# A change to a kernel

A Trainium2 kernel in raw Bass. Each change is traced through the code before it is run; then its result is given, and at the end why.

## The inputs

From the reference program:

~~~python
kernel_name = 'mk_adaln_ffn_d1_seqx_r4_ede8f9'
_drawn_inputs = setup_inputs
def setup_inputs(seed: int=0):
    np.random.seed(seed)
    _w = jnp.asarray
    def _rec_inputs():
        import jax
        import jax.numpy as jnp
        _rk = jax.random.key(seed)
        x = -0.000125 + 0.9999 * jax.random.normal(jax.random.fold_in(_rk, 1), (32, 256, 256), jnp.float32)
        _lenS = 256 - jax.random.randint(jax.random.fold_in(_rk, 7), (32,), 0, max(1, 256 // 4) + 1, jnp.int32)
        _lenS2 = 256 - jax.random.randint(jax.random.fold_in(_rk, 8), (32,), 0, max(1, 256 // 4) + 1, jnp.int32)
        cond_1024 = 0.00513981 + 1.0024 * jax.random.normal(jax.random.fold_in(_rk, 11), (32, 256), jnp.float32)
        return (x, cond_1024)
    x, cond_1024 = _rec_inputs()
    def _L0_cond_setup():
        import jax, jax.numpy as jnp
        import numpy as np
        IN_FEATURES = 256
        OUT_FEATURES = 256
        BATCH = 32
        SEQ = 256
        EPS = 1e-08
        key = jax.random.key(seed)
        k1, k2, k3 = jax.random.split(key, 3)
        Efou = jax.random.normal(k1, (BATCH, SEQ, IN_FEATURES), dtype=jnp.float32)
        y = jax.random.normal(k2, (BATCH, IN_FEATURES), dtype=jnp.float32)
        weight = jax.random.normal(k3, (IN_FEATURES, OUT_FEATURES), dtype=jnp.float32)
        return {'Efou': Efou, 'y': y, 'weight': weight}
    _L0_cond_all = _L0_cond_setup()
    _L0_cond_in = {k: v for k, v in _L0_cond_all.items() if k in ('weight',)}
    del _L0_cond_all
    def _L0_ffn_setup():
        import jax, jax.numpy as jnp
        import numpy as np
        B, S, D = (4, 512, 256)
        EXP = 4
        H = EXP * D
        E = 8
        TOP_K = 2
        key = jax.random.key(seed)
        ks = jax.random.split(key, 8)
        scale1 = 1.0 / np.sqrt(D)
        scale2 = 1.0 / np.sqrt(H)
        x = jax.random.normal(ks[0], (B, S, D), dtype=jnp.float32)
        W1 = jax.random.uniform(ks[1], (E, D, H), jnp.float32, -scale1, scale1)
        b1 = jax.random.uniform(ks[2], (E, H), jnp.float32, -scale1, scale1)
        W2 = jax.random.uniform(ks[3], (E, H, D), jnp.float32, -scale2, scale2)
        b2 = jax.random.uniform(ks[4], (E, D), jnp.float32, -scale2, scale2)
        Wr = jax.random.uniform(ks[5], (D, E), jnp.float32, -scale1, scale1)
        br = jax.random.uniform(ks[6], (E,), jnp.float32, -scale1, scale1)
        return {'input_emb': x, 'W1': W1, 'b1': b1, 'W2': W2, 'b2': b2, 'Wr': Wr, 'br': br}
    _L0_ffn_all = _L0_ffn_setup()
    _L0_ffn_in = {k: v for k, v in _L0_ffn_all.items() if k in ('W1', 'b1', 'W2', 'b2', 'Wr', 'br')}
    del _L0_ffn_all
    return {'x': x, 'cond_1024': cond_1024, 'L0_cond_weight': _L0_cond_in['weight'], 'L0_ffn_W1': _L0_ffn_in['W1'], 'L0_ffn_b1': _L0_ffn_in['b1'], 'L0_ffn_W2': _L0_ffn_in['W2'], 'L0_ffn_b2': _L0_ffn_in['b2'], 'L0_ffn_Wr': _L0_ffn_in['Wr'], 'L0_ffn_br': _L0_ffn_in['br']}
def setup_inputs(seed=0):
    import zlib
    import numpy as np
    out = dict(_drawn_inputs(seed))
    spreads = {}
    factors = {'L0_ffn_b1': 5.447, 'L0_ffn_b2': 4.419}
    for name, (base, spread) in spreads.items():
        noise = np.random.default_rng([zlib.crc32(name.encode()), seed]).standard_normal(out[name].shape)
        drawn = base * np.exp(spread * noise) if base else spread * noise
        out[name] = jnp.asarray(drawn.astype(out[name].dtype))
    for name, factor in factors.items():
        out[name] = (out[name] * factor).astype(out[name].dtype)
    return out
~~~

## The kernel

This version passes the check below. Parts that the changes do not touch are left out, as marked.

~~~python
import concourse.bass as bass
from concourse import mybir
from contextlib import ExitStack
def bass_adaln_moe_ffn(
    nc: bass.Bass,
    x: bass.AP,
    xT: bass.AP,
    condT: bass.AP,
    w: bass.AP,
    wT: bass.AP,
    wr: bass.AP,
    br: bass.AP,
    experts: bass.AP,
    b1: bass.AP,
    b2: bass.AP,
    slot_weight: bass.AP,
    out: bass.AP,
):
    f32 = mybir.dt.float32
    f32r = mybir.dt.float32r
    bf16 = mybir.dt.bfloat16
    i32 = mybir.dt.int32
    ALU = mybir.AluOpType
    ACT = mybir.ActivationFunctionType
    AX = mybir.AxisListType
    ds = bass.ds
    P = 128
    T, D = x.shape
    DC = D // P
    B = condT.shape[2]
    S = T // B
    ST = S // P
    NT = T // P
    E = br.shape[0]
    HC = b1.shape[2]
    NQ = experts.shape[1]
    CQ = HC // NQ
    QW = experts.shape[3]
    W1Q = DC * CQ * P
    TOPK = 2
    Q = (out.shape[0] - T) // P
    TB = Q * P
    MAXB = (TOPK * T + E * (TB - 1)) // TB
    NSC = MAXB * Q
    NJ = -(-T // TB)
    ZW = D + E
    EPS = 1e-8
    LAG = 2
    NHP = 2
    NHX = 4
    U = 8
    XG = 2
    NX = 4
    GT = U * ST
    NG = NT // GT
    NR = 21
    JW = 2 * E * 2
    TG = P // JW
    NTG = NT // TG
    HOT = 4
    INIT = 8
    z_rows = nc.dram_tensor("z_rows", (T + TB, ZW), f32, kind="Internal").ap()
    d_rows = nc.dram_tensor("d_rows", (B, ZW), f32, kind="Internal").ap()
    ctx = ExitStack()
    with ctx:
        def sb(name, shape, dt, stack=ctx):
            return stack.enter_context(nc.sbuf_tensor(name, shape, dt))
        def sem(name):
            return ctx.enter_context(nc.semaphore(name))
# ... lines 70 to 76 left out
        b2_all = sb("b2_all", [P, E, D], f32)
        ident = sb("ident", [P, P], f32)
        zero = sb("zero", [P, ZW], f32)
        raw = [sb(f"raw{k}", [P, QW], f32) for k in range(NQ)]
        cond_sb = sb("cond_sb", [P, DC, B], f32)
        ys = sb("ys", [P, DC, B], f32)
        ys2 = sb("ys2", [P, DC, B], f32)
        w_sb = sb("w_sb", [P, DC, D], f32)
        wT_sb = sb("wT_sb", [P, DC, D], f32)
        w2_sb = sb("w2_sb", [P, DC, D], f32)
        wr_sb = sb("wr_sb", [P, DC, E], f32)
        v = sb("v", [P, DC, B], f32)
        root = sb("root", [P, DC, B], f32)
        exp_tables = sb("exp_tables", [P, 1], f32)
        rough = sb("rough", [P, DC, B], f32)
        fix = sb("fix", [P, DC, B], f32)
        dT = sb("dT", [P, DC, B], f32)
        dwr = sb("dwr", [P, DC, B, E], f32)
        m_all = sb("m_all", [P, 2, DC, B * E], f32r)
        d_sb = sb("d_sb", [B, ZW], f32)
        br_rep = sb("br_rep", [P, E], f32)
        logit = sb("logit", [P, GT, E], f32)
        tie = sb("tie", [P, GT, E], f32)
        top = sb("top", [P, GT], f32)
        inv = sb("inv", [P, GT], f32)
        prob = sb("prob", [P, NT, E], f32)
        first = sb("first", [P, NT, E], f32)
        second = sb("second", [P, NT, E], f32)
        kept = sb("kept", [P, GT, E], f32)
        prefer = sb("prefer", [P, E], f32)
        chosen = sb("chosen", [P, E, NT], bf16)
        before = sb("before", [P, P], bf16)
# ... lines 109 to 131 left out
        z_all = sb("z_all", [P, NT, ZW], f32)
        stage_a = ExitStack()
        d_rep = sb("d_rep", [P, B, ZW], f32, stage_a)
        x_buf = sb("x_buf", [P, U // XG, DC, XG * S], f32, stage_a)
        x_s = [sb(f"x_s{u}", [P, DC, S], f32, stage_a) for u in range(2)]
        x_hi = [sb(f"x_hi{u}", [P, DC, S], f32r, stage_a) for u in range(NX)]
        x_lo = [sb(f"x_lo{u}", [P, DC, S], f32r, stage_a) for u in range(NX)]
        w_m = [sb(f"w_m{u}", [P, 2, DC, ZW], f32r, stage_a) for u in range(2)]
# ... lines 140 to 149 left out
        rank = sb("rank", [P, NT, E], f32, stage_r)
        mine = [sb(f"mine{k}", [P, NT, E], f32, stage_r) for k in range(TOPK)]
        hot = sb("hot", [P, TOPK, NT, 2, E, 2], bf16, stage_r)
# ... lines 153 to 168 left out
        psum = ctx.enter_context(nc.psum_tensor("psum", [P, 8, 512], f32))
        bank = [psum[:, i, :] for i in range(8)]
        d_ps, dr_ps = bank[0], bank[1]
        m_ps = [bank[2 + c] for c in range(DC)]
        z_ps = [psum[:, 4 + ST * u:4 + ST * (u + 1), 0:ZW] for u in range(2)]
        rank_ps, total_ps, table_ps, col_ps = bank[0], bank[1], bank[2], bank[3]
        BG = 512 // P
        part_ps = [bank[4 + i] for i in range(NTG // BG)]
# ... lines 177 to 190 left out
        s_drow = sem("s_drow")
        s_dst = sem("s_dst")
        s_drep = [sem(f"s_drep{g}") for g in range(NG)]
# ... lines 194 to 196 left out
        s_xhi = sem("s_xhi")
        s_xlo = sem("s_xlo")
        s_wm = sem("s_wm")
        s_zps = sem("s_zps")
        s_z = sem("s_z")
        s_route = sem("s_route")
        s_exp = sem("s_exp")
        s_chosen = sem("s_chosen")
        s_routed = sem("s_routed")
        s_zst = sem("s_zst")
        s_init = sem("s_init")
        s_rank = sem("s_rank")
        s_place = sem("s_place")
# ... lines 210 to 226 left out
        s_idxg = sem("s_idxg")
# ... lines 228 to 242 left out
        N_CONST = 17
        N_INPUTS = 4
        N_BIAS = 4
        N_BLOCKS = 4
        def blocks_of(eng):
            eng.wait_ge(s_blocks, N_BLOCKS)
            return eng.value_load(n_blocks[0:1, 0:1], min_val=2, max_val=MAXB)
        def last_of(eng):
            return eng.value_load(n_blocks[0:1, 1:2], min_val=1, max_val=MAXB - 1)
        def expert_of(eng, b):
            return eng.value_load(block_expert[0:1, ds(b, 1)], min_val=0, max_val=E - 1)
        block = ctx.enter_context(nc.Block())
        @block.sync
        def _(sp):
            sp.dma_start(cond_sb[:], condT).then_inc(s_in, 16)
            sp.dma_start(w_sb[:], w.rearrange("(c p) o -> p c o", p=P)).then_inc(s_in, 16)
            sp.dma_start(wT_sb[:], wT.rearrange("(c p) i -> p c i", p=P)).then_inc(s_in, 16)
            sp.dma_start(wr_sb[:], wr.rearrange("(c p) e -> p c e", p=P)).then_inc(s_in, 16)
            for g in range(U // XG):
                sp.dma_start(x_buf[:, g], xT[:, :, g * XG * S:(g + 1) * XG * S]).then_inc(s_x[g], 16)
            def copy_x(i):
                rows = T // INIT
                sp.dma_start(out[ds(i * rows, rows), :], x[ds(i * rows, rows), :]).then_inc(s_init, 16)
            def store_z(g):
                sp.wait_ge(s_routed, g + 1)
                sp.dma_start(z_rows[ds(g * GT * P, GT * P), :].rearrange("(n p) z -> p n z", p=P),
                             z_all[:, ds(g * GT, GT), :]).then_inc(s_zst, 16)
            def load_weights(e, k):
                sp.dma_start(raw[k][:], experts[e, k]).then_inc(s_raw[k], 16)
            def load_x(i):
                for g in range(U // XG):
                    sp.wait_ge(s_xs, ((i - 1) * U + (g + 1) * XG) * DC)
                    sp.dma_start(x_buf[:, g], xT[:, :, ds((i * U + g * XG) * S, XG * S)]).then_inc(s_x[g], 16)
            copy_x(0)
            sp.dma_start(br_rep[:], br.rearrange("(a e) -> a e", a=1).to_broadcast([P, E])).then_inc(s_bias, 16)
            sp.dma_start(weight_j[:], slot_weight).then_inc(s_bias, 16)
            sp.wait_ge(s_drow, 2)
            sp.dma_start(d_rows, d_sb[:]).then_inc(s_dst, 16)
            sp.wait_ge(s_dst, 16)
            def load_d(g):
                sp.dma_start(d_rep[:, g * U:(g + 1) * U, :].rearrange("p b z -> p (b z)"),
                             d_rows[g * U:(g + 1) * U, :].rearrange("(a b) z -> a (b z)", a=1)
                             .to_broadcast([P, U * ZW])).then_inc(s_drep[g], 16)
            for g in range(2):
                load_d(g)
# ... lines 288 to 318 left out
        def _(pool):
# ... lines 320 to 332 left out
            pool.affine_select(out=before[:], in_=before[:], compare_op=ALU.is_ge, fill=1.0, base=0,
                               pattern=[[-1, P]], channel_multiplier=1).then_inc(s_const, 1)
            pool.iota(prefer[:], pattern=[[-1, E]], base=E, channel_multiplier=0, **exact).then_inc(s_const, 1)
            pool.iota(steps[:], pattern=[[TB, NJ]], base=0, channel_multiplier=0, **exact).then_inc(s_const, 1)
            pool.iota(blocks[:], pattern=[[1, MAXB + 1]], base=0, channel_multiplier=0, **exact).then_inc(s_const, 1)
# ... lines 338 to 344 left out
                pool.dma_start(out[T + q * P:T + (q + 1) * P, :], zero[:, 0:D]).then_inc(s_put, 16)
            def x_lo_of(u, b):
                pool.wait_ge(s_xhi, b + 1)
                pool.tensor_tensor(out=x_lo[u % NX][:], in0=x_s[u % 2][:], in1=x_hi[u % NX][:].bitcast(f32),
                                   op=ALU.subtract).then_inc(s_xlo, 1)
            def router_columns(u, b, fresh):
                if not fresh:
                    pool.wait_ge(s_zps, b - 1)
                pool.tensor_copy(w_m[u % 2][:, :, :, D:ZW], m_all[:, :, :, ds(b * E, E)]).then_inc(s_wm, 1)
            pool.wait_ge(s_w, 6 * DC)
            for u in range(U):
# ... lines 356 to 362 left out
            for g in range(NTG):
                pool.tensor_scalar(col_hot[:, g, :], iota_col[:], col_j[:, g:g + 1], weight_j[:, g:g + 1],
                                   ALU.is_equal, ALU.mult).then_inc(s_colhot, 1)
            n = blocks_of(pool)
            pool.wait_ge(s_idx, 2)
            def gather(b, copied, count, constant):
                pool.tensor_copy(idx_get[:], idx_all[:, ds(b * Q, Q)]).then_inc(copied, 1)
                pool.wait_ge(*constant)
                pool.wait_ge(copied, count)
                for q in range(Q):
                    pool.indirect_dma_start(
                        out=z_row[:, q, :], out_offset=None, in_=z_rows,
                        in_offset=bass.IndirectOffsetOnAxis(ap=idx_get[:, q:q + 1], axis=0)).then_inc(s_get, 16)
            def row_free(b):
                pool.wait_ge(s_zt, b + 1)
                pool.wait_ge(s_rnext, b + 1)
            def scatter_add(b):
                pool.tensor_copy(idx_put[:], idx_all[:, ds(b * Q, Q)]).then_inc(s_idxp, 1)
                pool.wait_ge(s_init, INIT * 16)
                pool.wait_ge(s_idxp, b + 1)
                for q in range(Q):
                    pool.indirect_dma_start(
                        out=out, out_offset=bass.IndirectOffsetOnAxis(ap=idx_put[:, q:q + 1], axis=0),
                        in_=y[:, q, :], in_offset=None, compute_op=ALU.add).then_inc(s_put, 16)
            rows_stored = (s_zst, (NG + Q) * 16)
            gather(0, s_idxg0, 1, rows_stored)
            row_free(0)
            gather(1, s_idxg0, 2, rows_stored)
            with pool.Fori(1, n) as b:
                row_free(b)
                gather(b + 1, s_idxg, b, (s_routed, NG))
                pool.wait_ge(s_y, b * Q)
                pool.wait_ge(s_put, b * (16 * Q))
                scatter_add(b - 1)
# ... lines 397 to 404 left out
        def _(act):
            act.wait_ge(s_v, 1)
            act.activation(root[:], v[:], ACT.Sqrt).then_inc(s_root, 1)
            act.activation(exp_tables[:], v[:, 0, 0:1], ACT.Exp).then_inc(s_tables, 1)
            def x_hi_of(u, i, b):
                if u % XG == 0:
                    act.wait_ge(s_x[u // XG], (i + 1) * 16)
                for c in range(DC):
                    act.activation(x_s[u % 2][:, c, :], x_buf[:, u // XG, c, (u % XG) * S:(u % XG + 1) * S],
                                   ACT.Copy, scale=ys[:, c, ds(b, 1)]).then_inc(s_xs, 1)
                act.wait_ge(s_xs, (b + 1) * DC)
                act.activation(x_hi[u % NX][:], x_s[u % 2][:], ACT.Copy).then_inc(s_xhi, 1)
            def softmax_exp(g):
                act.wait_ge(s_route, g * NR + 3)
                act.activation(prob[:, ds(g * GT, GT), :], logit[:], ACT.Exp).then_inc(s_exp, 1)
            act.wait_ge(s_ys, 1)
            for u in range(U):
                if u >= NX:
                    act.wait_ge(s_zps, u - NX + 1)
                if u >= 2:
                    act.wait_ge(s_xlo, u - 1)
                x_hi_of(u, 0, u)
            with act.Fori(1, NG) as i:
                for u in range(U):
                    act.wait_ge(s_zps, i * U + u - NX + 1)
                    act.wait_ge(s_xlo, i * U + u - 1)
                    x_hi_of(u, i, i * U + u)
                    if u == 5:
                        softmax_exp(i - 1)
            softmax_exp(NG - 1)
            for k in range(TOPK):
                act.wait_ge(s_hot, 2 * (k + 1))
                act.activation(hot[:, k, :, 1], hot[:, k, :, 0], ACT.Copy, scale=row_no[:, 0:1]).then_inc(s_hot2, 1)
            act.wait_ge(s_colps, 1)
            act.activation(col_j[:], col_ps[:, 0:NTG], ACT.Copy).then_inc(s_colj, 1)
            for i in range(NTG // BG):
                act.wait_ge(s_part, (i + 1) * BG)
                act.activation(partial[:, i * 512:(i + 1) * 512], part_ps[i], ACT.Copy).then_inc(s_psb, 1)
            n = blocks_of(act)
            act.wait_ge(s_bias, N_BIAS * 16)
            def weights_hi(b, k, e, fresh):
                act.wait_ge(s_raw[k], e * 16 + 16)
                if not fresh:
                    act.wait_ge(s_h2, (b - 1) * HC + (k + 1) * CQ)
                act.activation(w_hi[k][:], raw[k][:], ACT.Copy).then_inc(s_whi, 1)
            def z_hi_of(b, fresh):
                act.wait_ge(s_zt, b + 1)
                if not fresh:
                    act.wait_ge(s_h1, b * HC)
                for c in range(DC):
                    act.activation(z_hi[:, c, :], zt_ps[c][:, 0:TB], ACT.Copy).then_inc(s_zhi, 1)
# ... lines 456 to 486 left out
        def _(dve):
            done = {}
            def step(ins, s):
                done[s.name] = done.get(s.name, 0) + 1
                ins.then_inc(s, 1)
                dve.wait_ge(s, done[s.name])
# ... lines 493 to 512 left out
            dve.tensor_tensor(out=dwr[:], in0=dT[:].unsqueeze(3).to_broadcast([P, DC, B, E]),
                              in1=wr_sb[:].unsqueeze(2).to_broadcast([P, DC, B, E]), op=ALU.mult).then_inc(s_d, 1)
            dve.wait_ge(s_dr, 1)
            dve.wait_ge(s_const, N_CONST)
            for c in range(DC):
                dve.tensor_copy(d_sb[:, c * P:(c + 1) * P], dr_ps[0:B, c * P:(c + 1) * P]).then_inc(s_drow, 1)
            dve.wait_ge(s_m, 1)
            for c in range(DC):
                dve.tensor_copy(m_all[:, 0, c, :], m_ps[c][:, 0:B * E]).then_inc(s_w, 1)
            dve.wait_ge(s_w, 5 * DC)
            for c in range(DC):
                dve.tensor_tensor(out=m_all[:, 1, c, :], in0=m_ps[c][:, 0:B * E],
                                  in1=m_all[:, 0, c, :].bitcast(f32), op=ALU.subtract).then_inc(s_w, 1)
            dve.wait_ge(s_w, 6 * DC)
            def z_of(u, b):
                dve.wait_ge(s_zps, b + 1)
                dve.tensor_tensor(out=z_all[:, ds(b * ST, ST), :], in0=z_ps[u % 2],
                                  in1=d_rep[:, ds(b, 1), :].to_broadcast([P, ST, ZW]), op=ALU.mult).then_inc(s_z, 1)
            def over_e(a):
                return a[:].unsqueeze(2).to_broadcast([P, GT, E])
            def route(u, g):
                tiles = ds(g * GT, GT)
                p_g, first_g, second_g = prob[:, tiles, :], first[:, tiles, :], second[:, tiles, :]
                prefer_g = prefer[:].unsqueeze(1).to_broadcast([P, GT, E])
                def step(n, ins):
                    ins.then_inc(s_route, 1)
                    dve.wait_ge(s_route, g * NR + n)
                if u == 0:
                    dve.wait_ge(s_z, (g + 1) * U)
                    step(1, dve.tensor_tensor(out=logit[:], in0=z_all[:, tiles, D:ZW],
                                              in1=br_rep[:].unsqueeze(1).to_broadcast([P, GT, E]), op=ALU.add))
                    step(2, dve.tensor_reduce(top[:], logit[:], AX.X, ALU.max))
                    step(3, dve.tensor_tensor(out=logit[:], in0=logit[:], in1=over_e(top), op=ALU.subtract))
                if u == 3:
                    dve.wait_ge(s_exp, g + 1)
                    step(4, dve.tensor_reduce(top[:], p_g, AX.X, ALU.add))
                    step(5, dve.reciprocal(inv[:], top[:]))
                    step(6, dve.tensor_tensor(out=p_g, in0=p_g, in1=over_e(inv), op=ALU.mult))
                if u == 4:
                    step(7, dve.tensor_reduce(top[:], p_g, AX.X, ALU.max))
                    step(8, dve.tensor_tensor(out=tie[:], in0=p_g, in1=over_e(top), op=ALU.is_equal))
                    step(9, dve.tensor_tensor(out=tie[:], in0=tie[:], in1=prefer_g, op=ALU.mult))
                    step(10, dve.tensor_reduce(top[:], tie[:], AX.X, ALU.max))
                if u == 5:
                    step(11, dve.tensor_tensor(out=first_g, in0=tie[:], in1=over_e(top), op=ALU.is_equal))
                    step(12, dve.scalar_tensor_tensor(out=logit[:], in0=first_g, scalar=-4.0, in1=p_g,
                                                      op0=ALU.mult, op1=ALU.add))
                    step(13, dve.tensor_reduce(top[:], logit[:], AX.X, ALU.max))
                    step(14, dve.tensor_tensor(out=tie[:], in0=logit[:], in1=over_e(top), op=ALU.is_equal))
                if u == 6:
                    step(15, dve.tensor_tensor(out=tie[:], in0=tie[:], in1=prefer_g, op=ALU.mult))
                    step(16, dve.tensor_reduce(top[:], tie[:], AX.X, ALU.max))
                    step(17, dve.tensor_tensor(out=second_g, in0=tie[:], in1=over_e(top), op=ALU.is_equal))
                    step(18, dve.tensor_tensor(out=tie[:], in0=first_g, in1=second_g, op=ALU.add))
                    dve.tensor_copy(chosen[:, :, tiles].rearrange("p e n -> p n e"), tie[:]).then_inc(s_chosen, 1)
                if u == 7:
                    step(19, dve.tensor_tensor(out=kept[:], in0=p_g, in1=tie[:], op=ALU.mult))
                    step(20, dve.tensor_reduce(top[:], kept[:], AX.X, ALU.add))
                    step(21, dve.reciprocal(inv[:], top[:]))
                    dve.tensor_tensor(out=z_all[:, tiles, D:ZW], in0=kept[:], in1=over_e(inv),
                                      op=ALU.mult).then_inc(s_routed, 1)
            dve.wait_ge(s_drep[0], 16)
            for u in range(U):
                z_of(u, u)
            dve.wait_ge(s_bias, 2 * 16)
            dve.wait_ge(s_drep[1], 16)
            for u in range(U):
                z_of(u, U + u)
                route(u, 0)
            for g in range(2, NG):
                dve.wait_ge(s_drep[g], 16)
            with dve.Fori(2, NG) as i:
                for u in range(U):
                    z_of(u, i * U + u)
                    route(u, i - 1)
            for u in range(U):
                route(u, NG - 1)
            def e_major(a):
                return a[:, 0:E * NT].rearrange("p (e n) -> p e n", e=E)
            def by_tile(a):
                return a[:, 0:E * NT].rearrange("p (e n) -> p n e", e=E)
            dve.wait_ge(s_zps, NT // ST)
            step(dve.memset(seen[:, 0:1], 0.0), s_place)
            dve.wait_ge(s_rank, 2)
# ... lines 597 to 602 left out
            dve.tensor_single_scalar(col_i[:], seen_i[:], P.bit_length() - 1,
                                     op=ALU.logical_shift_right).then_inc(s_place, 1)
            done[s_place.name] += 1
            step(dve.tensor_tensor(out=rank[:], in0=by_tile(rank_ps),
                                   in1=by_tile(rest_i), op=ALU.add), s_place)
            for k, best in enumerate((first, second)):
                step(dve.tensor_tensor(out=mine[k][:], in0=best[:], in1=rank[:], op=ALU.mult), s_place)
                step(dve.tensor_reduce(place[:, k, :], mine[k][:], AX.X, ALU.add), s_place)
            step(dve.tensor_scalar(over[:], place[:], float(P), None, ALU.is_ge), s_place)
            step(dve.scalar_tensor_tensor(out=row[:], in0=over[:], scalar=-float(P), in1=place[:],
                                          op0=ALU.mult, op1=ALU.add), s_place)
            for k, best in enumerate((first, second)):
                dve.tensor_tensor(out=hot[:, k, :, 0, :, 1], in0=best[:],
                                  in1=over[:, k, :].unsqueeze(2).to_broadcast([P, NT, E]), op=ALU.mult).then_inc(s_hot, 1)
                dve.wait_ge(s_hot, 2 * k + 1)
                dve.tensor_tensor(out=hot[:, k, :, 0, :, 0], in0=best[:], in1=hot[:, k, :, 0, :, 1],
                                  op=ALU.subtract).then_inc(s_hot, 1)
            step(dve.tensor_tensor(out=count_e[:], in0=seen[:, 1:E * NT + 1].rearrange("p (e n) -> p e n", e=E)[:, :, NT - 1],
                                   in1=start_e, op=ALU.subtract), s_place)
# ... lines 622 to 626 left out
            dve.tensor_copy(n_blocks[:, 0:1], nb_end[:, E - 1:E]).then_inc(s_blocks, 1)
            dve.tensor_scalar(n_blocks[:, 1:2], nb_end[:, E - 1:E], -1.0, None, ALU.add).then_inc(s_blocks, 1)
            step(dve.tensor_tensor(out=past[:], in0=blocks[:].unsqueeze(2).to_broadcast([P, MAXB + 1, E]),
                                   in1=nb_end[:].unsqueeze(1).to_broadcast([P, MAXB + 1, E]), op=ALU.is_ge), s_place)
            step(dve.tensor_reduce(ended[:], past[:], AX.X, ALU.add), s_place)
            dve.tensor_scalar(block_expert[:], ended[:], float(E - 1), None, ALU.min).then_inc(s_blocks, 1)
            for k in range(NQ):
                dve.memset(began[:, k:k + 1], 0.0).then_inc(s_wlo, 1)
# ... lines 635 to 655 left out
            def weights_lo(b, k):
                dve.wait_ge(s_whi, b * NQ + k + 1)
                dve.tensor_tensor(out=w_lo[k][:], in0=raw[k][:], in1=w_hi[k][:].bitcast(f32),
                                  op=ALU.subtract).then_inc(s_wlo, 1)
            def z_lo_of(b):
                for c in range(DC):
                    dve.wait_ge(s_zhi, b * DC + c + 1)
                    dve.tensor_tensor(out=z_lo[:, c, :], in0=zt_ps[c][:, 0:TB], in1=z_hi[:, c, :].bitcast(f32),
                                      op=ALU.subtract).then_inc(s_zlo, 1)
            def take_weights(b, fresh):
                e = expert_of(dve, b)
                dve.wait_ge(s_get, (b + 1) * (16 * Q))
                if not fresh:
                    dve.wait_ge(s_rcur, b)
                dve.tensor_copy(r_next[:], z_row[:, :, ds(e + D, 1)].rearrange("p q a -> p (q a)")).then_inc(s_rnext, 1)
            def y_of(b):
                dve.wait_ge(s_h2, (b + 1) * HC)
                dve.wait_ge(s_b2r, (b + 1) * Q)
                dve.wait_ge(s_put, (b + 1) * (16 * Q))
                for q in range(Q):
                    dve.scalar_tensor_tensor(out=y[:, q, :], in0=y_ps[q][:, 0:D], scalar=r_cur[:, q:q + 1],
                                             in1=b2_r[:, q, :], op0=ALU.mult, op1=ALU.add).then_inc(s_y, 1)
            def weights_of_block(b, fresh):
                dve.wait_ge(s_rnext, b + 1)
                if not fresh:
                    dve.wait_ge(s_y, b * Q)
                dve.tensor_copy(r_cur[:], r_next[:]).then_inc(s_rcur, 1)
# ... lines 683 to 714 left out
        def _(pe):
            pe.wait_ge(s_ys, 3)
            for oc in range(DC):
                for c in range(DC):
                    ins = pe.matmul(d_ps[:, oc * B:(oc + 1) * B], w2_sb[:, c, oc * P:(oc + 1) * P], ys2[:, c, :],
                                    start=(c == 0), stop=(c == DC - 1))
            ins.then_inc(s_sum, 1)
            pe.wait_ge(s_d, 5)
            pe.wait_ge(s_const, N_CONST)
            for c in range(DC):
                ins = pe.transpose(dr_ps[0:B, c * P:(c + 1) * P], dT[:, c, :], ident[:])
            ins.then_inc(s_dr, 1)
            pe.wait_ge(s_d, 6)
            for ic in range(DC):
                for c in range(DC):
                    ins = pe.matmul(m_ps[ic][:, 0:B * E], wT_sb[:, c, ic * P:(ic + 1) * P],
                                    dwr[:, c, :, :].rearrange("p b e -> p (b e)"), start=(c == 0), stop=(c == DC - 1))
            ins.then_inc(s_m, 1)
            def project(u, b):
                pe.wait_ge(s_xlo, b + 1)
                pe.wait_ge(s_wm, b + 1)
                for j in range(ST):
                    t = slice(j * P, (j + 1) * P)
                    for c in range(DC):
                        zp = z_ps[u % 2][:, j, :]
                        pe.matmul(zp, x_hi[u % NX][:, c, t], w_m[u % 2][:, 0, c, :], start=(c == 0), stop=False)
                        pe.matmul(zp, x_hi[u % NX][:, c, t], w_m[u % 2][:, 1, c, :], start=False, stop=False)
                        ins = pe.matmul(zp, x_lo[u % NX][:, c, t], w_m[u % 2][:, 0, c, :], start=False,
                                        stop=(c == DC - 1))
                ins.then_inc(s_zps, 1)
            pe.wait_ge(s_w, 6 * DC)
            for u in range(U):
                if u >= 2:
                    pe.wait_ge(s_z, u - 1)
                project(u, u)
            with pe.Fori(1, NG) as i:
                for u in range(U):
                    pe.wait_ge(s_z, i * U + u - 1)
                    project(u, i * U + u)
            pe.wait_ge(s_chosen, NG)
            chosen_all = chosen[:].rearrange("p e n -> p (e n)")
            pe.matmul(rank_ps[:, 0:NT * E], before[:], chosen_all, start=True, stop=True).then_inc(s_rank, 1)
            pe.matmul(total_ps[:, 0:NT * E], ones_bf[:], chosen_all, start=True, stop=True).then_inc(s_rank, 1)
            pe.wait_ge(s_colof, 4)
            for g in range(NTG):
                ins = pe.matmul(col_ps[:, g:g + 1],
                                col_of[:, g * TG:(g + 1) * TG].rearrange("p t s e o -> p (t s e o)"),
                                ident_bf[:, 0:1], start=True, stop=True)
            ins.then_inc(s_colps, 1)
            pe.wait_ge(s_hot2, TOPK)
            for g in range(NTG):
# ... lines 766 to 780 left out
            def transpose_z(b):
                pe.wait_ge(s_get, (b + 1) * (16 * Q))
                for c in range(DC):
                    for q in range(Q):
                        ins = pe.transpose(zt_ps[c][:, q * P:(q + 1) * P], z_row[:, q, c * P:(c + 1) * P], ident[:])
                ins.then_inc(s_zt, 1)
            def w1(part, c, dc):
                o = dc * CQ * P + (c % CQ) * P
                return part[c // CQ][:, o:o + P]
            def w2(part, c):
                o = W1Q + (c % CQ) * D
                return part[c // CQ][:, o:o + D]
# ... lines 793 to 805 left out
            def second_product(b, c, fresh):
                pe.wait_ge(s_hlo, b * HC + c + 1)
                if c == 0 and not fresh:
                    pe.wait_ge(s_y, b * Q)
                for q in range(Q):
                    hi = h_hi[c % NHX][:, q * P:(q + 1) * P]
                    lo = h_lo[c % NHX][:, q * P:(q + 1) * P]
                    yp = y_ps[q][:, 0:D]
                    pe.matmul(yp, hi, w2(w_hi, c), start=(c == 0), stop=False)
                    pe.matmul(yp, hi, w2(w_lo, c), start=False, stop=False)
                    ins = pe.matmul(yp, lo, w2(w_hi, c), start=False, stop=(c == HC - 1))
                ins.then_inc(s_h2, 1)
            def block_of_pe(b, fresh):
                for c in range(HC):
                    if c == HC - 1:
                        transpose_z(b + 1)
                    first_product(b, c, fresh)
                    if c >= LAG:
                        second_product(b, c - LAG, fresh)
                for c in range(HC - LAG, HC):
                    second_product(b, c, fresh)
# ... lines 827 to 830 left out
def kernel(**inputs):
# ... lines 832 to 835 left out
    P = 128
    Q = 3
    a = {k: _np.asarray(v) for k, v in inputs.items()}
    x = a["x"]
    B, S, D = x.shape
    w = a["L0_cond_weight"]
    W1, W2 = a["L0_ffn_W1"], a["L0_ffn_W2"]
    E, _, H = W1.shape
    HC, DC, NQ = H // P, D // P, 4
# ... lines 845 to 858 left out
    NT = B * S // P
    JW = 4 * E
# ... lines 861 to 865 left out
    args = [nc.dram_tensor(k, v.shape, _mybir.dt.from_np(v.dtype), kind="ExternalInput").ap()
            for k, v in arrays.items()]
    out = nc.dram_tensor("out", (B * S + Q * P, D), _mybir.dt.from_np(x.dtype), kind="ExternalOutput").ap()
# ... lines 869 to 872 left out
~~~

## The check

Each version is built for the chip and then run in the instruction-level simulator with its race detector on. The run must end, and the outputs must be finite and agree with the reference within bounds. A version can fail by a data race, a semaphore race, a deadlock, NaN or inf, wrong values, a read of memory that it has not written, or a refusal by the build. The simulator fills memory that was never written with NaN and refuses most reads of bytes that still belong to an earlier tile. The race detector takes semaphore waits and drains, with what follows from them, as order. Queue order serves between TensorE's matmuls and transposes, except in the row-tile case below; on another engine it does not order a compute instruction's write after an earlier compute instruction's read, whatever the distance. It also counts as data races, when nothing orders them, two engines on one PSUM bank and 32-partition quadrant, reads included; two matmuls from different row tiles of one tiling mode into one bank and quadrant; and two Pool instructions in which different Q7 cores both read or both write the same 16 partitions, the cores being counted from each operand's start partition. A wait on an engine's compute instruction covers its earlier compute instructions. Most reads of SBUF or PSUM bytes last written under another tensor's name are refused, padding included.

## Change 1, to the kernel above

~~~diff
--- before.py
+++ after.py
@@ -50,10 +50,12 @@
     NHX = 4
     U = 8
     XG = 2
+    NS = 4
     NX = 4
     GT = U * ST
     NG = NT // GT
-    NR = 21
+    N_BEST = 10
+    N_NEXT = 12
     JW = 2 * E * 2
     TG = P // JW
     NTG = NT // TG
@@ -77,13 +79,16 @@
         b2_all = sb("b2_all", [P, E, D], f32)
         ident = sb("ident", [P, P], f32)
         zero = sb("zero", [P, ZW], f32)
+        start = ExitStack()
+        w_sb = sb("w_sb", [P, DC, D], f32, start)
+        wT_sb = sb("wT_sb", [P, DC, D], f32, start)
+        w2_sb = sb("w2_sb", [P, DC, D], f32, start)
+        dwr = sb("dwr", [P, DC, B, E], f32, start)
+        start.close()
         raw = [sb(f"raw{k}", [P, QW], f32) for k in range(NQ)]
         cond_sb = sb("cond_sb", [P, DC, B], f32)
         ys = sb("ys", [P, DC, B], f32)
         ys2 = sb("ys2", [P, DC, B], f32)
-        w_sb = sb("w_sb", [P, DC, D], f32)
-        wT_sb = sb("wT_sb", [P, DC, D], f32)
-        w2_sb = sb("w2_sb", [P, DC, D], f32)
         wr_sb = sb("wr_sb", [P, DC, E], f32)
         v = sb("v", [P, DC, B], f32)
         root = sb("root", [P, DC, B], f32)
@@ -91,7 +96,6 @@
         rough = sb("rough", [P, DC, B], f32)
         fix = sb("fix", [P, DC, B], f32)
         dT = sb("dT", [P, DC, B], f32)
-        dwr = sb("dwr", [P, DC, B, E], f32)
         m_all = sb("m_all", [P, 2, DC, B * E], f32r)
         d_sb = sb("d_sb", [B, ZW], f32)
         br_rep = sb("br_rep", [P, E], f32)
@@ -99,7 +103,14 @@
         tie = sb("tie", [P, GT, E], f32)
         top = sb("top", [P, GT], f32)
         inv = sb("inv", [P, GT], f32)
-        prob = sb("prob", [P, NT, E], f32)
+        best = sb("best", [P, GT], f32)
+        rest = sb("rest", [P, GT, E], f32)
+        tie2 = sb("tie2", [P, GT, E], f32)
+        top2 = sb("top2", [P, GT], f32)
+        inv2 = sb("inv2", [P, GT], f32)
+        both = sb("both", [P, GT, E], f32)
+        expo = sb("expo", [P, GT, E], f32)
+        prob = sb("prob", [P, GT, E], f32)
         first = sb("first", [P, NT, E], f32)
         second = sb("second", [P, NT, E], f32)
         kept = sb("kept", [P, GT, E], f32)
@@ -133,7 +144,7 @@
         stage_a = ExitStack()
         d_rep = sb("d_rep", [P, B, ZW], f32, stage_a)
         x_buf = sb("x_buf", [P, U // XG, DC, XG * S], f32, stage_a)
-        x_s = [sb(f"x_s{u}", [P, DC, S], f32, stage_a) for u in range(2)]
+        x_s = [sb(f"x_s{u}", [P, DC, S], f32, stage_a) for u in range(NS)]
         x_hi = [sb(f"x_hi{u}", [P, DC, S], f32r, stage_a) for u in range(NX)]
         x_lo = [sb(f"x_lo{u}", [P, DC, S], f32r, stage_a) for u in range(NX)]
         w_m = [sb(f"w_m{u}", [P, 2, DC, ZW], f32r, stage_a) for u in range(2)]
@@ -170,7 +181,8 @@
         bank = [psum[:, i, :] for i in range(8)]
         d_ps, dr_ps = bank[0], bank[1]
         m_ps = [bank[2 + c] for c in range(DC)]
-        z_ps = [psum[:, 4 + ST * u:4 + ST * (u + 1), 0:ZW] for u in range(2)]
+        NZ = 8 // ST
+        z_ps = [psum[:, (4 + ST * u) % 8:(4 + ST * u) % 8 + ST, 0:ZW] for u in range(NZ)]
         rank_ps, total_ps, table_ps, col_ps = bank[0], bank[1], bank[2], bank[3]
         BG = 512 // P
         part_ps = [bank[4 + i] for i in range(NTG // BG)]
@@ -199,10 +211,10 @@
         s_wm = sem("s_wm")
         s_zps = sem("s_zps")
         s_z = sem("s_z")
-        s_route = sem("s_route")
+        s_best = sem("s_best")
+        s_next = sem("s_next")
         s_exp = sem("s_exp")
         s_chosen = sem("s_chosen")
-        s_routed = sem("s_routed")
         s_zst = sem("s_zst")
         s_init = sem("s_init")
         s_rank = sem("s_rank")
@@ -264,7 +276,7 @@
                 rows = T // INIT
                 sp.dma_start(out[ds(i * rows, rows), :], x[ds(i * rows, rows), :]).then_inc(s_init, 16)
             def store_z(g):
-                sp.wait_ge(s_routed, g + 1)
+                sp.wait_ge(s_next, (g + 1) * N_NEXT)
                 sp.dma_start(z_rows[ds(g * GT * P, GT * P), :].rearrange("(n p) z -> p n z", p=P),
                              z_all[:, ds(g * GT, GT), :]).then_inc(s_zst, 16)
             def load_weights(e, k):
@@ -345,7 +357,7 @@
                 pool.dma_start(out[T + q * P:T + (q + 1) * P, :], zero[:, 0:D]).then_inc(s_put, 16)
             def x_lo_of(u, b):
                 pool.wait_ge(s_xhi, b + 1)
-                pool.tensor_tensor(out=x_lo[u % NX][:], in0=x_s[u % 2][:], in1=x_hi[u % NX][:].bitcast(f32),
+                pool.tensor_tensor(out=x_lo[u % NX][:], in0=x_s[u % NS][:], in1=x_hi[u % NX][:].bitcast(f32),
                                    op=ALU.subtract).then_inc(s_xlo, 1)
             def router_columns(u, b, fresh):
                 if not fresh:
@@ -390,7 +402,7 @@
             gather(1, s_idxg0, 2, rows_stored)
             with pool.Fori(1, n) as b:
                 row_free(b)
-                gather(b + 1, s_idxg, b, (s_routed, NG))
+                gather(b + 1, s_idxg, b, (s_next, NG * N_NEXT))
                 pool.wait_ge(s_y, b * Q)
                 pool.wait_ge(s_put, b * (16 * Q))
                 scatter_add(b - 1)
@@ -406,31 +418,37 @@
             act.wait_ge(s_v, 1)
             act.activation(root[:], v[:], ACT.Sqrt).then_inc(s_root, 1)
             act.activation(exp_tables[:], v[:, 0, 0:1], ACT.Exp).then_inc(s_tables, 1)
-            def x_hi_of(u, i, b):
+            def x_s_of(u, i, b):
                 if u % XG == 0:
                     act.wait_ge(s_x[u // XG], (i + 1) * 16)
                 for c in range(DC):
-                    act.activation(x_s[u % 2][:, c, :], x_buf[:, u // XG, c, (u % XG) * S:(u % XG + 1) * S],
+                    act.activation(x_s[u % NS][:, c, :], x_buf[:, u // XG, c, (u % XG) * S:(u % XG + 1) * S],
                                    ACT.Copy, scale=ys[:, c, ds(b, 1)]).then_inc(s_xs, 1)
+            def x_hi_of(u, b):
                 act.wait_ge(s_xs, (b + 1) * DC)
-                act.activation(x_hi[u % NX][:], x_s[u % 2][:], ACT.Copy).then_inc(s_xhi, 1)
+                act.activation(x_hi[u % NX][:], x_s[u % NS][:], ACT.Copy).then_inc(s_xhi, 1)
             def softmax_exp(g):
-                act.wait_ge(s_route, g * NR + 3)
-                act.activation(prob[:, ds(g * GT, GT), :], logit[:], ACT.Exp).then_inc(s_exp, 1)
+                act.wait_ge(s_best, g * N_BEST + 3)
+                act.activation(expo[:], logit[:], ACT.Exp).then_inc(s_exp, 1)
             act.wait_ge(s_ys, 1)
             for u in range(U):
-                if u >= NX:
-                    act.wait_ge(s_zps, u - NX + 1)
-                if u >= 2:
-                    act.wait_ge(s_xlo, u - 1)
-                x_hi_of(u, 0, u)
+                if u >= NS:
+                    act.wait_ge(s_xlo, u - NS + 1)
+                x_s_of(u, 0, u)
+                if u > NX:
+                    act.wait_ge(s_zps, u - NX)
+                if u >= 1:
+                    x_hi_of(u - 1, u - 1)
             with act.Fori(1, NG) as i:
                 for u in range(U):
-                    act.wait_ge(s_zps, i * U + u - NX + 1)
-                    act.wait_ge(s_xlo, i * U + u - 1)
-                    x_hi_of(u, i, i * U + u)
-                    if u == 5:
+                    act.wait_ge(s_xlo, i * U + u - NS + 1)
+                    x_s_of(u, i, i * U + u)
+                    act.wait_ge(s_zps, i * U + u - NX)
+                    x_hi_of((u - 1) % U, i * U + u - 1)
+                    if u == 6:
                         softmax_exp(i - 1)
+            act.wait_ge(s_zps, NG * U - NX)
+            x_hi_of(U - 1, NG * U - 1)
             softmax_exp(NG - 1)
             for k in range(TOPK):
                 act.wait_ge(s_hot, 2 * (k + 1))
@@ -526,67 +544,98 @@
             dve.wait_ge(s_w, 6 * DC)
             def z_of(u, b):
                 dve.wait_ge(s_zps, b + 1)
-                dve.tensor_tensor(out=z_all[:, ds(b * ST, ST), :], in0=z_ps[u % 2],
+                dve.tensor_tensor(out=z_all[:, ds(b * ST, ST), :], in0=z_ps[u % NZ],
                                   in1=d_rep[:, ds(b, 1), :].to_broadcast([P, ST, ZW]), op=ALU.mult).then_inc(s_z, 1)
             def over_e(a):
                 return a[:].unsqueeze(2).to_broadcast([P, GT, E])
-            def route(u, g):
+            prefer_g = prefer[:].unsqueeze(1).to_broadcast([P, GT, E])
+            def best_step(n, g, has_next):
+                if n == 1:
+                    dve.wait_ge(s_z, (g + 1) * U)
+                else:
+                    dve.wait_ge(s_best, g * N_BEST + n - 1)
+                if n == 1:
+                    ins = dve.tensor_tensor(out=logit[:], in0=z_all[:, ds(g * GT, GT), D:ZW],
+                                            in1=br_rep[:].unsqueeze(1).to_broadcast([P, GT, E]), op=ALU.add)
+                if n == 2:
+                    ins = dve.tensor_reduce(top[:], logit[:], AX.X, ALU.max)
+                if n == 3:
+                    ins = dve.tensor_tensor(out=logit[:], in0=logit[:], in1=over_e(top), op=ALU.subtract)
+                if n == 4:
+                    dve.wait_ge(s_exp, g + 1)
+                    ins = dve.tensor_reduce(top[:], expo[:], AX.X, ALU.add)
+                if n == 5:
+                    ins = dve.reciprocal(inv[:], top[:])
+                if n == 6:
+                    if has_next:
+                        dve.wait_ge(s_next, (g - 1) * N_NEXT + 9)
+                    ins = dve.tensor_tensor(out=prob[:], in0=expo[:], in1=over_e(inv), op=ALU.mult)
+                if n == 7:
+                    ins = dve.tensor_reduce(top[:], prob[:], AX.X, ALU.max)
+                if n == 8:
+                    ins = dve.tensor_tensor(out=tie[:], in0=prob[:], in1=over_e(top), op=ALU.is_equal)
+                if n == 9:
+                    ins = dve.tensor_tensor(out=tie[:], in0=tie[:], in1=prefer_g, op=ALU.mult)
+                if n == 10:
+                    ins = dve.tensor_reduce(best[:], tie[:], AX.X, ALU.max)
+                ins.then_inc(s_best, 1)
+            def next_step(n, g):
                 tiles = ds(g * GT, GT)
-                p_g, first_g, second_g = prob[:, tiles, :], first[:, tiles, :], second[:, tiles, :]
-                prefer_g = prefer[:].unsqueeze(1).to_broadcast([P, GT, E])
-                def step(n, ins):
-                    ins.then_inc(s_route, 1)
-                    dve.wait_ge(s_route, g * NR + n)
-                if u == 0:
-                    dve.wait_ge(s_z, (g + 1) * U)
-                    step(1, dve.tensor_tensor(out=logit[:], in0=z_all[:, tiles, D:ZW],
-                                              in1=br_rep[:].unsqueeze(1).to_broadcast([P, GT, E]), op=ALU.add))
-                    step(2, dve.tensor_reduce(top[:], logit[:], AX.X, ALU.max))
-                    step(3, dve.tensor_tensor(out=logit[:], in0=logit[:], in1=over_e(top), op=ALU.subtract))
-                if u == 3:
-                    dve.wait_ge(s_exp, g + 1)
-                    step(4, dve.tensor_reduce(top[:], p_g, AX.X, ALU.add))
-                    step(5, dve.reciprocal(inv[:], top[:]))
-                    step(6, dve.tensor_tensor(out=p_g, in0=p_g, in1=over_e(inv), op=ALU.mult))
-                if u == 4:
-                    step(7, dve.tensor_reduce(top[:], p_g, AX.X, ALU.max))
-                    step(8, dve.tensor_tensor(out=tie[:], in0=p_g, in1=over_e(top), op=ALU.is_equal))
-                    step(9, dve.tensor_tensor(out=tie[:], in0=tie[:], in1=prefer_g, op=ALU.mult))
-                    step(10, dve.tensor_reduce(top[:], tie[:], AX.X, ALU.max))
-                if u == 5:
-                    step(11, dve.tensor_tensor(out=first_g, in0=tie[:], in1=over_e(top), op=ALU.is_equal))
-                    step(12, dve.scalar_tensor_tensor(out=logit[:], in0=first_g, scalar=-4.0, in1=p_g,
-                                                      op0=ALU.mult, op1=ALU.add))
-                    step(13, dve.tensor_reduce(top[:], logit[:], AX.X, ALU.max))
-                    step(14, dve.tensor_tensor(out=tie[:], in0=logit[:], in1=over_e(top), op=ALU.is_equal))
-                if u == 6:
-                    step(15, dve.tensor_tensor(out=tie[:], in0=tie[:], in1=prefer_g, op=ALU.mult))
-                    step(16, dve.tensor_reduce(top[:], tie[:], AX.X, ALU.max))
-                    step(17, dve.tensor_tensor(out=second_g, in0=tie[:], in1=over_e(top), op=ALU.is_equal))
-                    step(18, dve.tensor_tensor(out=tie[:], in0=first_g, in1=second_g, op=ALU.add))
-                    dve.tensor_copy(chosen[:, :, tiles].rearrange("p e n -> p n e"), tie[:]).then_inc(s_chosen, 1)
-                if u == 7:
-                    step(19, dve.tensor_tensor(out=kept[:], in0=p_g, in1=tie[:], op=ALU.mult))
-                    step(20, dve.tensor_reduce(top[:], kept[:], AX.X, ALU.add))
-                    step(21, dve.reciprocal(inv[:], top[:]))
-                    dve.tensor_tensor(out=z_all[:, tiles, D:ZW], in0=kept[:], in1=over_e(inv),
-                                      op=ALU.mult).then_inc(s_routed, 1)
-            dve.wait_ge(s_drep[0], 16)
-            for u in range(U):
-                z_of(u, u)
+                first_g, second_g = first[:, tiles, :], second[:, tiles, :]
+                if n == 1:
+                    dve.wait_ge(s_best, (g + 1) * N_BEST)
+                else:
+                    dve.wait_ge(s_next, g * N_NEXT + n - 1)
+                if n == 1:
+                    ins = dve.tensor_tensor(out=first_g, in0=tie[:], in1=over_e(best), op=ALU.is_equal)
+                if n == 2:
+                    ins = dve.scalar_tensor_tensor(out=rest[:], in0=first_g, scalar=-4.0, in1=prob[:],
+                                                   op0=ALU.mult, op1=ALU.add)
+                if n == 3:
+                    ins = dve.tensor_reduce(top2[:], rest[:], AX.X, ALU.max)
+                if n == 4:
+                    ins = dve.tensor_tensor(out=tie2[:], in0=rest[:], in1=over_e(top2), op=ALU.is_equal)
+                if n == 5:
+                    ins = dve.tensor_tensor(out=tie2[:], in0=tie2[:], in1=prefer_g, op=ALU.mult)
+                if n == 6:
+                    ins = dve.tensor_reduce(top2[:], tie2[:], AX.X, ALU.max)
+                if n == 7:
+                    ins = dve.tensor_tensor(out=second_g, in0=tie2[:], in1=over_e(top2), op=ALU.is_equal)
+                if n == 8:
+                    ins = dve.tensor_tensor(out=both[:], in0=first_g, in1=second_g, op=ALU.add)
+                if n == 9:
+                    dve.tensor_copy(chosen[:, :, tiles].rearrange("p e n -> p n e"), both[:]).then_inc(s_chosen, 1)
+                    ins = dve.tensor_tensor(out=kept[:], in0=prob[:], in1=both[:], op=ALU.mult)
+                if n == 10:
+                    ins = dve.tensor_reduce(top2[:], kept[:], AX.X, ALU.add)
+                if n == 11:
+                    ins = dve.reciprocal(inv2[:], top2[:])
+                if n == 12:
+                    ins = dve.tensor_tensor(out=z_all[:, tiles, D:ZW], in0=kept[:], in1=over_e(inv2), op=ALU.mult)
+                ins.then_inc(s_next, 1)
+            BEST = ((1, 2), (3,), (), (), (4, 5), (6, 7), (8, 9), (10,))
+            NEXT = ((1, 2), (3, 4), (5, 6), (7, 8), (9,), (10,), (11,), (12,))
+            def route(u, g_best, g_next):
+                for k in range(2):
+                    if g_next is not None and k < len(NEXT[u]):
+                        next_step(NEXT[u][k], g_next)
+                    if k < len(BEST[u]):
+                        best_step(BEST[u][k], g_best, g_next is not None)
             dve.wait_ge(s_bias, 2 * 16)
             dve.wait_ge(s_drep[1], 16)
             for u in range(U):
                 z_of(u, U + u)
-                route(u, 0)
+                route(u, 0, None)
             for g in range(2, NG):
                 dve.wait_ge(s_drep[g], 16)
             with dve.Fori(2, NG) as i:
                 for u in range(U):
                     z_of(u, i * U + u)
-                    route(u, i - 1)
+                    route(u, i - 1, i - 2)
             for u in range(U):
-                route(u, NG - 1)
+                route(u, NG - 1, NG - 2)
+            for n in range(1, N_NEXT + 1):
+                next_step(n, NG - 1)
             def e_major(a):
                 return a[:, 0:E * NT].rearrange("p (e n) -> p e n", e=E)
             def by_tile(a):
@@ -605,17 +654,17 @@
             done[s_place.name] += 1
             step(dve.tensor_tensor(out=rank[:], in0=by_tile(rank_ps),
                                    in1=by_tile(rest_i), op=ALU.add), s_place)
-            for k, best in enumerate((first, second)):
-                step(dve.tensor_tensor(out=mine[k][:], in0=best[:], in1=rank[:], op=ALU.mult), s_place)
+            for k, is_mine in enumerate((first, second)):
+                step(dve.tensor_tensor(out=mine[k][:], in0=is_mine[:], in1=rank[:], op=ALU.mult), s_place)
                 step(dve.tensor_reduce(place[:, k, :], mine[k][:], AX.X, ALU.add), s_place)
             step(dve.tensor_scalar(over[:], place[:], float(P), None, ALU.is_ge), s_place)
             step(dve.scalar_tensor_tensor(out=row[:], in0=over[:], scalar=-float(P), in1=place[:],
                                           op0=ALU.mult, op1=ALU.add), s_place)
-            for k, best in enumerate((first, second)):
-                dve.tensor_tensor(out=hot[:, k, :, 0, :, 1], in0=best[:],
+            for k, is_mine in enumerate((first, second)):
+                dve.tensor_tensor(out=hot[:, k, :, 0, :, 1], in0=is_mine[:],
                                   in1=over[:, k, :].unsqueeze(2).to_broadcast([P, NT, E]), op=ALU.mult).then_inc(s_hot, 1)
                 dve.wait_ge(s_hot, 2 * k + 1)
-                dve.tensor_tensor(out=hot[:, k, :, 0, :, 0], in0=best[:], in1=hot[:, k, :, 0, :, 1],
+                dve.tensor_tensor(out=hot[:, k, :, 0, :, 0], in0=is_mine[:], in1=hot[:, k, :, 0, :, 1],
                                   op=ALU.subtract).then_inc(s_hot, 1)
             step(dve.tensor_tensor(out=count_e[:], in0=seen[:, 1:E * NT + 1].rearrange("p (e n) -> p e n", e=E)[:, :, NT - 1],
                                    in1=start_e, op=ALU.subtract), s_place)
@@ -736,7 +785,7 @@
                 for j in range(ST):
                     t = slice(j * P, (j + 1) * P)
                     for c in range(DC):
-                        zp = z_ps[u % 2][:, j, :]
+                        zp = z_ps[u % NZ][:, j, :]
                         pe.matmul(zp, x_hi[u % NX][:, c, t], w_m[u % 2][:, 0, c, :], start=(c == 0), stop=False)
                         pe.matmul(zp, x_hi[u % NX][:, c, t], w_m[u % 2][:, 1, c, :], start=False, stop=False)
                         ins = pe.matmul(zp, x_lo[u % NX][:, c, t], w_m[u % 2][:, 0, c, :], start=False,
@@ -744,12 +793,14 @@
                 ins.then_inc(s_zps, 1)
             pe.wait_ge(s_w, 6 * DC)
             for u in range(U):
-                if u >= 2:
-                    pe.wait_ge(s_z, u - 1)
+                if u == 1:
+                    pe.wait_ge(s_drow, 2)
+                if u >= NZ:
+                    pe.wait_ge(s_z, u - NZ + 1)
                 project(u, u)
             with pe.Fori(1, NG) as i:
                 for u in range(U):
-                    pe.wait_ge(s_z, i * U + u - 1)
+                    pe.wait_ge(s_z, i * U + u - NZ + 1)
                     project(u, i * U + u)
             pe.wait_ge(s_chosen, NG)
             chosen_all = chosen[:].rearrange("p e n -> p (e n)")
~~~

### Trace

1. The hunks in order.
 - Constants: `NS = 4` is added; `NR` gives way to `N_BEST = 10` and `N_NEXT = 12`.
 - SBUF: `w_sb`, `wT_sb`, `w2_sb`, `dwr` move into a stack `start`, closed before `raw` is allocated.
 - New `best`, `rest`, `tie2`, `top2`, `inv2`, `both`, `expo`; `prob` shrinks to one group.
 - `x_s` goes from 2 to NS buffers.
 - `z_ps` goes from 2 to `NZ = 8 // ST` slots, over all eight banks.
 - Semaphores: `s_route` and `s_routed` become `s_best` and `s_next`.
 - Sync: `store_z` waits on `s_next`.
 - Pool: `x_lo_of` indexes `x_s[u % NS]`; `gather` takes `(s_next, NG * N_NEXT)`.
 - Scalar: `x_hi_of` is split into `x_s_of` and a one-late `x_hi_of`; the exponential goes to `expo`.
 - Vector: `route` is split into `best_step` and `next_step`; the calls around it change, and the block `dve.wait_ge(s_drep[0], 16)` with `z_of(u, u)` is removed.
 - Vector: the loop variable `best` is renamed `is_mine`.
 - Tensor: `z_ps[u % NZ]`, a wait on `s_drow`, and waits on `s_z` with distance NZ.

2. Shapes. T = 8192, S = 256, ST = 2, NT = 64, U = 8, GT = 16, NG = 4, E = 8, DC = 2, NZ = 4. There are 32 sequences b = 0..31, eight per group.

3. Space. The four start buffers are 2 KiB each per partition, so 8 KiB now lies under `raw`. `x_s` grows by 4 KiB, the four new [P, GT, E] buffers add 2 KiB, the three [P, GT] ones 192 bytes, and `prob` gives back 1.5 KiB. The total falls.

4. Do the loads of `raw` race with the first use of `w_sb`, `wT_sb`, `w2_sb` and `dwr`? QW is 2·2·128 + 2·256 = 1024 elements, 4 KiB, so `raw[0]` and `raw[1]` cover them. The last readers are the `m_ps` matmuls, before `s_m`. The calls of `load_weights` are in left-out lines 288 to 318, so their order against `s_m` cannot be seen. The place stays open and carries no verdict.

5. PSUM slots. u % 4 = 0 gives banks 4, 5; 1 gives 6, 7; 2 gives (4+4)%8 = 0, so banks 0, 1; 3 gives banks 2, 3. Banks 2 and 3 held `m_ps`, last read by the subtractions that bring `s_w` to 6·DC, which the tensor engine waits for. Bank 1 held `dr_ps`, read by the `d_sb` copies that increment `s_drow`; `pe.wait_ge(s_drow, 2)` at u = 1 precedes project(2). The Vector work on `d_ps` in bank 0 leads to `dT`, which `pe.wait_ge(s_d, 5)` awaited; its exact lines are left out.

6. Scalar prologue by hand. u = 0: `x_s_of(0)`. u = 1: `x_s_of(1)`, then `x_hi_of(0, 0)` after `s_xs` ≥ 2. The wait is met by the first two increments of one engine whose queue is strict FIFO, and it covers x_s[0]. u = 4: `s_xlo` ≥ 1 frees x_s[0]. u = 5: `s_zps` ≥ 1 frees x_hi[0] for sequence 4. u = 7: `s_zps` ≥ 3 for sequence 6. No trip here asks for something that depends on itself.

7. Tensor prologue by hand. u = 0..3: project(0) to project(3) run once `s_xlo` and `s_wm` reach 1..4; `s_zps` reaches 4. At u = 4, `if u >= NZ: pe.wait_ge(s_z, u - NZ + 1)` asks for `s_z` ≥ 1. Who raises `s_z` to 1? The only printed increment is in `z_of`: `op=ALU.mult).then_inc(s_z, 1)`.

8. The Vector calls of `z_of`. Before the change, the sequence was `dve.wait_ge(s_drep[0], 16)`, then `for u in range(U): z_of(u, u)`, then the group with `z_of(u, U + u)`. The hunk deletes the first three lines and adds no counterpart. After the definition of `route`, the new text runs `dve.wait_ge(s_bias, 2 * 16)`, `dve.wait_ge(s_drep[1], 16)`, then `z_of(0, 8)`. That call begins with `dve.wait_ge(s_zps, b + 1)`, which is `s_zps` ≥ 9.

9. Could some left-out line perform the missing eight calls? `z_of` is defined inside the Vector function after lines 493 to 512, so these cannot call it, and the hunk shows every line from its definition through the `Fori`. The next left-out Vector lines, 597 to 602, come after `dve.wait_ge(s_zps, NT // ST)`, far later. An increment elsewhere is not credible: the passing kernel's 32 calls already give exactly the counts that `s_z` waits expect, such as `dve.wait_ge(s_z, (g + 1) * U)` for g = 3.

10. The resulting state. Vector waits for `s_zps` ≥ 9. Tensor has made `s_zps` = 4 and waits for `s_z` ≥ 1. Only Vector can raise `s_z`, and only after its wait. The cycle is closed on every schedule. Scalar goes on to i = 1, u = 1, where `act.wait_ge(s_zps, i * U + u - NX)` asks for 5 and stops as well. Pool's `pool.wait_ge(s_zps, b - 1)` stops at b = 6 if not earlier. Sync's `store_z(0)` needs `s_next` ≥ 12, which is never reached. No engine breaks the cycle.

11. Even without the block, `best_step(1, 0, ...)` would need `s_z` ≥ 8 and read `z_all` tiles 0..15, which nobody writes before it. That read lies behind the wait of step 8 and is not reached.

12. The routing order, briefly. `best_step(6)` overwrites `prob` only after `s_next` ≥ (g-1)·12 + 9, where the last reader of `prob` is step 9. `tie` is rewritten at best step 8, after that same wait, which covers `next_step(1)`. `expo` is rewritten by Scalar after `s_best` ≥ g·10 + 3, which covers step 6 of the previous group. `kept` at step 9 comes after `s_next` ≥ g·12 + 8, beyond step 12 of the earlier group. In the loop, the exponential at u = 6 needs `s_zps` ≥ i·8 + 2, and Vector waits for it only at u = 4 of the same i, after draining sequences up to i·8 + 4; no second cycle appears.

13. Legality: `expo` is SBUF fp32 written by Scalar, and every new Vector operand is SBUF except `z_ps`, the single PSUM input of `z_of`. Pool touches no PSUM.

14. Weighing. The deadlock between `s_z` ≥ 1 and `s_zps` ≥ 9 is certain and arises early, in the first group. The only rival is the unseen place of the `raw` loads, which could give a data race before the stall if issued soon after `s_drow`. The forecast is a deadlock.

Verdict before the run: it deadlocks (chance of passing: 2 in 100).

### Result

The version deadlocked.

~~~text
DeadlockException: Deadlock detected!
simulate(): machine quiescent with 16 timeline(s) still parked — deadlock:
  core 0 I-1329: parked on SemWait { wait: SyncWait { sync_type: semaphore, id: 126, ant_name: Some("s_zps"), wait_mode: sem_ge_imm, wait_value: Some(9), wait_reg: None }, receive_overhead_ns: 7 }
  core 0 I-2153: parked on SemWait { wait: SyncWait { sync_type: semaphore, id: 127, ant_name: Some("s_z"), wait_mode: sem_ge_imm, wait_value: Some(1), wait_reg: None }, receive_overhead_ns: 12 }
  core 0 I-2926: parked on SemWait { wait: SyncWait { sync_type: semaphore, id: 122, ant_name: Some("s_xs"), wait_mode: sem_ge_reg, wait_value: None, wait_reg: Some("SP_tmp_101") }, receive_overhead_ns: 0 }
  core 0 I-438: parked on SemWait { wait: SyncWait { sync_type: semaphore, id: 126, ant_name: Some("s_zps"), wait_mode: sem_ge_imm, wait_value: Some(5), wait_reg: None }, receive_overhead_ns: 35 }
[cut]
~~~

## Trying a fix

Steps 8 and 10 found this: `I-1329` waits for `s_zps` 9 in `z_of(0, 8)`, `I-2153` for `s_z` 1. A repair must supply the first group's `s_drep[0]` wait and eight `z_of` calls, before `z_of(u, U + u)`, since all counts assume sequence order.

~~~diff
--- before.py
+++ after.py
@@ -622,4 +622,7 @@
                     if k < len(BEST[u]):
                         best_step(BEST[u][k], g_best, g_next is not None)
+            dve.wait_ge(s_drep[0], 16)
+            for u in range(U):
+                z_of(u, u)
             dve.wait_ge(s_bias, 2 * 16)
             dve.wait_ge(s_drep[1], 16)
~~~

`z_of(0, 0)` needs only `s_zps` ≥ 1 and raises `s_z` to 1, which frees `project(4, 4)`. All 32 products are then written in order, and tiles 0 to 15 exist before `best_step(1, 0, False)`. The patch adds no buffer. The remaining risks lie in left-out Sync lines: the place of the `raw` loads over `w_sb`, and a `store_z` that now waits one group longer. Passing is likely. Chance of passing: 88 in 100.

The patched version passed the check.

The run confirms that the three lines cure the fault, though the patched version was not run on a chip. They restore only what the hunk deleted and give up none of the change: the split routing and the deeper buffers stay. The forecast's risks in the `raw` loads and `store_z` rest on left-out Sync lines. The check passed with them, but no run tested any hunk alone. The printed code shows no second place to mend.

## Why change 1 failed

The deciding rule comes from the code: each of the two waits, Vector's for `s_zps` ≥ 9 and Tensor's for `s_z` ≥ 1, needs an increment that only the other side can make, and makes only after its own wait. Before the change, the first group's `z_of` calls ran before the paired loop, so each product was drained in sequence order. A chip would be harmed too, for the Trainium skill's page "Debugging Trainium Hangs" names unsatisfiable semaphore waits as a cause of hangs (not run).

The trace in hindsight. Steps 7 to 9 decided it, and they hold: they set the counts that Tensor and Vector can reach against the calls that the hunk deletes.

Step 4 rested on left-out lines: whether the `raw` loads race with the last reads of `w_sb` and `dwr`. The patched version keeps that layout and shows no race in the simulator, which settles the doubt for the checker only. The unread part of step 5, the last use of `d_ps` in bank 0, is settled to the same extent.

Step 10's Scalar wait for 5 holds; it stands inside a `Fori`, where the value depends on `i`. The printed wait for 5 is an immediate one, so it is likely the Pool wait that the same step names at b = 6.

To carry over. When a change rewrites a software-pipelined loop and its prologue, count the calls of each producer again from sequence 0, and compare the first value each consumer waits for with what the other engine can reach by then.
